# A change to a kernel

A Trainium2 kernel in raw Bass. Each change is traced through the code before it is run; then its result is given, and at the end why.

## The inputs

From the reference program:

~~~python
kernel_name = 'mk_seq_preln_d1_jaxref_r4_d73c2d'
_drawn_inputs = setup_inputs
def setup_inputs(seed: int=0):
    np.random.seed(seed)
    _w = jnp.asarray
    def _L0_attn_setup():
        import jax, jax.numpy as jnp
        import numpy as np
        D_MODEL = 256
        NUM_HEADS = 16
        B, S = (1, 1024)
        key = jax.random.key(seed)
        kx, kq, kk, kv, ko = jax.random.split(key, 5)
        std = (1.0 / D_MODEL) ** 0.5
        def trunc(k):
            return std * jax.random.truncated_normal(k, -3.0, 3.0, (D_MODEL, D_MODEL), dtype=jnp.float32)
        return {'x': jax.random.normal(kx, (B, S, D_MODEL), dtype=jnp.float32), 'W_Q': trunc(kq), 'W_K': trunc(kk), 'W_V': trunc(kv), 'W_O': trunc(ko)}
    _L0_attn_in = _L0_attn_setup()
    def _L0_ffn_setup():
        import jax, jax.numpy as jnp
        import numpy as np
        HIDDEN = 256
        MOE_FF = 128
        SHARED_FF = 704
        NUM_EXPERTS = 16
        TOP_K = 2
        NORM_TOPK = True
        key = jax.random.key(seed)
        ks = jax.random.split(key, 8)
        s = 0.02
        return {'layer_input': jax.random.normal(ks[0], (1, 512, HIDDEN), dtype=jnp.float32), 'gate_w': jax.random.normal(ks[1], (NUM_EXPERTS, HIDDEN), dtype=jnp.float32) * s, 'w_gate_up': jax.random.normal(ks[2], (NUM_EXPERTS, HIDDEN, 2 * MOE_FF), dtype=jnp.float32) * s, 'w_down': jax.random.normal(ks[3], (NUM_EXPERTS, MOE_FF, HIDDEN), dtype=jnp.float32) * s, 'shared_w_gate': jax.random.normal(ks[4], (SHARED_FF, HIDDEN), dtype=jnp.float32) * s, 'shared_w_up': jax.random.normal(ks[5], (SHARED_FF, HIDDEN), dtype=jnp.float32) * s, 'shared_w_down': jax.random.normal(ks[6], (HIDDEN, SHARED_FF), dtype=jnp.float32) * s, 'shared_gate_w': jax.random.normal(ks[7], (1, HIDDEN), dtype=jnp.float32) * s}
    _L0_ffn_in = _L0_ffn_setup()
    _d = {'L0_attn_x': _L0_attn_in['x'], 'L0_attn_W_Q': _L0_attn_in['W_Q'], 'L0_attn_W_K': _L0_attn_in['W_K'], 'L0_attn_W_V': _L0_attn_in['W_V'], 'L0_attn_W_O': _L0_attn_in['W_O'], 'L0_ffn_gate_w': _L0_ffn_in['gate_w'], 'L0_ffn_w_gate_up': _L0_ffn_in['w_gate_up'], 'L0_ffn_w_down': _L0_ffn_in['w_down'], 'L0_ffn_shared_w_gate': _L0_ffn_in['shared_w_gate'], 'L0_ffn_shared_w_up': _L0_ffn_in['shared_w_up'], 'L0_ffn_shared_w_down': _L0_ffn_in['shared_w_down'], 'L0_ffn_shared_gate_w': _L0_ffn_in['shared_gate_w']}
    _x0 = _d['L0_attn_x']
    _d['L0_attn_x'] = jax.random.normal(jax.random.fold_in(jax.random.key(seed), 1), (8, 512, 256), dtype=_x0.dtype)
    del _x0
    return _d
def setup_inputs(seed=0):
    import zlib
    import numpy as np
    out = dict(_drawn_inputs(seed))
    spreads = {}
    factors = {'L0_ffn_gate_w': 7.261,
     'L0_ffn_w_gate_up': 6.734,
     'L0_ffn_w_down': 6.73,
     'L0_ffn_shared_w_gate': 4.117,
     'L0_ffn_shared_w_up': 4.06,
     'L0_ffn_shared_w_down': 4.078,
     'L0_ffn_shared_gate_w': 8.0}
    for name, (base, spread) in spreads.items():
        noise = np.random.default_rng([zlib.crc32(name.encode()), seed]).standard_normal(out[name].shape)
        drawn = base * np.exp(spread * noise) if base else spread * noise
        out[name] = jnp.asarray(drawn.astype(out[name].dtype))
    for name, factor in factors.items():
        out[name] = (out[name] * factor).astype(out[name].dtype)
    return out
~~~

## The kernel

This version passes the check below. Parts that the changes do not touch are left out, as marked.

~~~python
import concourse.bass as bass
from concourse import mybir
from contextlib import ExitStack
P = 128
B, S, D = 8, 512, 256
H, DH = 16, 16
DK = D // P
TB = S // P
NT = B * TB
HU = 8
GH = 4
UNITS = H // HU
GROUPS = HU // GH
STRIP = P // GH
E = 16
LOGITS = E + 1
EPS = 1e-5
NEG = -1.0e30
SCALE = float(DH) ** -0.5
HALVES = 2
SLOTS_U = HU // HALVES
PARTS = 4
ROWS = P // HALVES
PART_M = 3
BANK = 512
PAIRS = 5
PAIR = 2 * BANK
def block_of(head, kt):
    slot, half = divmod(head, HALVES)
    width = (TB - kt) * P
    if kt == 0:
        return slot, half * BANK, width
    if kt == 1:
        return 2 + slot, half * BANK, width
    if kt == 3:
        return 2 + slot, half * BANK + 3 * P, width
    return 4, half * BANK + slot * 2 * P, width
MAX_JOBS = []
for g in range(GROUPS):
    MAX_JOBS += [(qt, (2 * g + s,)) for qt in (3, 2) for s in range(2)] + [(1, (2 * g, 2 * g + 1))]
MAX_JOBS += [(0, (0, 1, 2, 3))]
MAX_SPLIT = [[0, 1, 2, 3, 4, 5], [5, 6, 7, 8, 9, 11]]
BANKS = 8
def phase_steps(it, u, with_max, with_scores, between):
    steps = []
    scored = (it - 1, 1) if u == 0 else (it, 0)
    for g in range(GROUPS):
        for p in range(PAIRS):
            if with_scores:
                steps.append(("S", (*scored, g, p)))
            if with_max:
                steps += [("max", (it, u, n, half)) for n in range(MAX_SPLIT[g][p], MAX_SPLIT[g][p + 1]) for half in range(HALVES)]
            steps += between.get((g, p), [])
    return steps
def steps_of_batch(it):
    before, this, after = it >= 1, it < B, it + 1 < B
    def only(condition, *steps):
        return list(steps) if condition else []
# ... lines 59 to 82 left out
BANKS_OF = {"S": HALVES, "PV": 1}
SPLIT_STEPS = ("xT", "Q", "K", "oTT")
class Schedule:
    def __init__(self):
        self.batches = [START_STEPS] + [steps_of_batch(it) for it in range(B + 1)]
        self.steps = [step for part in self.batches for step in part]
        self.place = {step: n for n, step in enumerate(self.steps)}
        assert len(self.place) == len(self.steps)
        self.banked = [(*step, n) for step in self.steps for n in range(BANKS_OF.get(step[0], step[0] in EMPTIED_BY))]
        self.banked_place = {step: n for n, step in enumerate(self.banked)}
# ... lines 93 to 106 left out
    def freed(self, kind, which, n=0):
        if kind == "S":
            b, u, g, p = which
            return "exp", HALVES * (PAIRS * (GROUPS * (UNITS * b + u) + g) + p) + n + 1
        if kind == "PV":
            return "copy", UNITS * GROUPS * which[0] + which[1] + 1
# ... lines 113 to 116 left out
def is_number(value, *which):
    return isinstance(value, int) and value in which
class Chain:
    def __init__(self, engine, sem):
        self.engine, self.sem, self.n = engine, sem, 0
    def step(self, instruction):
        instruction.then_inc(self.sem, 1)
        self.n += 1
    def wait(self):
        self.engine.wait_ge(self.sem, self.n)
class Ticks(Chain):
    def __init__(self, engine, sem, tiny):
        super().__init__(engine, sem)
        self.tiny = tiny
    def tick(self):
        if self.n:
            self.wait()
        self.step(self.tiny())
def exact_product(pe, out, stationary, moving, start, stop):
    (s_hi, s_lo), (m_hi, m_lo) = stationary, moving
    pe.matmul(out, s_hi, m_hi, start=start, stop=False)
    pe.matmul(out, s_hi, m_lo, start=False, stop=False)
    return pe.matmul(out, s_lo, m_hi, start=False, stop=stop)
def build_attention(nc, ctx, ident, stacks, projected, w_lo, x, wq, wk, wv, wo, gates, shared_up, shared_down, logits_all, top, index,
                    qk_dram, x1_dram, xn2_dram, xg_dram):
    f32, f32r, bf16 = mybir.dt.float32, mybir.dt.float32r, mybir.dt.bfloat16
    ALU, ACT, AX = mybir.AluOpType, mybir.ActivationFunctionType, mybir.AxisListType
    def sb(name, shape, dt):
        return ctx.enter_context(nc.sbuf_tensor(name, shape, dt))
    def ps(name, shape):
        return ctx.enter_context(nc.psum_tensor(name, shape, f32))
    def sem(name):
# ... lines 149 to 156 stand in the diff
    xn = sb("xn", [P, TB, D], f32)
    xT_hi = sb("xT_hi", [P, DK, S], f32r)
    xT_lo = sb("xT_lo", [P, DK, S], f32r)
    even = stacks[:, :].rearrange("p (n s t) -> p n s t", n=2 * UNITS, s=SLOTS_U)
    qk = projected[:, :].rearrange("p (u op part t) -> p u op part t", u=UNITS, op=2, part=2)
    qk_sb = [qk[:, u] for u in range(UNITS)]
    q_st = [[even[:, 2 * u], sb(f"q_st{u}", [P, SLOTS_U, S], f32r)] for u in range(UNITS)]
    k_st = [[even[:, 2 * u + 1], sb(f"k_st{u}", [P, SLOTS_U, S], f32r)] for u in range(UNITS)]
    up_parts, down_parts, stage, xn_f, _ = ffn_views(stacks, projected, w_lo)
    chunks = []
    for src, (hi, lo) in ((shared_up, up_parts), (shared_down, down_parts)):
        width = FF if src is shared_up else EW
        for first in range(0, src.shape[1], width):
            cols = slice(first, first + width)
            chunks.append((src[:, cols], hi[:, cols], lo[:, cols]))
    assert len(chunks) == 6
    v_aug = [sb(f"v_aug{n}", [P, TB, H, STRIP], f32) for n in range(2)]
    probs = sb("probs", [P, GROUPS, PAIRS * PAIR], f32)
    wstage = probs[:, 0, 0:4 * DK * D].rearrange("p (n k d) -> p n k d", n=4, k=DK)
    const_rows = probs[0:P // PARTS, 1, 0:2 * SLOTS_U * S].rearrange("p (op n) -> p op n", op=2)
    neg_max = [sb(f"neg_max{u}", [P, TB, HU], f32) for u in range(UNITS)]
    max_row = [sb(f"max_row{u}", [HU, S], f32r) for u in range(UNITS)]
    o_raw = sb("o_raw", [P, 2, S], f32)
    inverse = sb("inverse", [P, TB, GH], f32)
    o_tok = sb("o_tok", [P, TB, D], f32)
    oT_hi, oT_lo = sb("oT_hi", [P, DK, S], f32r), sb("oT_lo", [P, DK, S], f32r)
    x1 = sb("x1", [P, TB, D], f32)
    xn2 = sb("xn2", [P, TB, D], f32)
    x2T = sb("x2T", [P, DK, S], f32)
    stats = [sb(f"stats{n}", [P, TB, 6], f32) for n in range(2)]
    mean_var = [sb(f"mean_var{n}", [P, TB, 2], f32) for n in range(2)]
    rstd = [sb(f"rstd{n}", [P, TB], f32) for n in range(2)]
    pool_scratch, dve_scratch = sb("pool_scratch", [1, 1], f32), sb("dve_scratch", [1, 1], f32)
    ps_w = ps("ps_w", [P, BANKS, BANK])
    weights_in, gates_in = [sem(f"weights_in{n}") for n in range(4)], sem("gates_in")
    w_hi_made, w_lo_made = sem("w_hi_made"), sem("w_lo_made")
    zeros_made, rows_made, const_rows_out = sem("zeros_made"), sem("rows_made"), sem("const_rows_out")
    zero_rows_out = sem("zero_rows_out")
    x_in, xres_in = sem("x_in"), sem("xres_in")
    moments_done = [sem(f"moments_done{n}") for n in range(2)]
    rstd_done, xn_done, xn2_done = sem("rstd_done"), sem("xn_done"), sem("xn2_done")
    work_ready = sem("work_ready")
    freed = {"act": sem("freed_by_act"), "dve": sem("freed_by_dve")}
    hi_done = sem("hi_done")
    stack_out = sem("stack_out")
    stack_in = [sem(f"stack_in{u}") for u in range(UNITS)]
    max_row_in = [sem(f"max_row_in{u}") for u in range(UNITS)]
    scores_ready, exp_done, mask_done = sem("scores_ready"), sem("exp_done"), sem("mask_done")
    pv_done, o_copied = sem("pv_done"), sem("o_copied")
    emptied = {**freed, "exp": exp_done, "copy": o_copied}
    x1_out, xn2_out = sem("x1_out"), sem("xn2_out")
    shared_in, shared_hi, shared_lo = [sem("shared_in0"), sem("shared_in1")], sem("shared_hi"), sem("shared_lo")
    first_in = sem("first_in")
    dve_chain, pool_chain, dve_ticks, pool_ticks = (sem(n) for n in ("dve_chain", "pool_chain", "dve_ticks", "pool_ticks"))
    x_v = x.rearrange("b (t p) d -> b p t d", p=P)
    x1_v = x1_dram.rearrange("(b t p) d -> b p t d", b=B, p=P)
    xn2_v = xn2_dram.rearrange("(b t p) d -> b p t d", b=B, p=P)
# ... lines 214 to 220 left out
    def rows_ready(b):
        return 16 * HALVES * (b + 1)
    def weight_view(tile, n, u):
        cols = tile[:, u * P:(u + 1) * P]
        return cols.rearrange("p (h d s) -> p h d s", h=HALVES, d=DH) if n < 2 else cols
    def weight_source(n, k, u):
        cols = wstage[:, n, k, u * P:(u + 1) * P]
        return cols.rearrange("p (s h d) -> p h d s", h=HALVES, d=DH) if n < 2 else cols
    block = ctx.enter_context(nc.Block())
    @block.sync
    def _(sp):
        def stack_out_of_sbuf(b, u):
# ... lines 233 to 235 left out
            for op, parts in enumerate((Q_PARTS, K_PARTS)):
                rows = qk_dram[u, op].rearrange("(hd n) s t -> hd s n t", n=PARTS)
                for n, part in enumerate(parts):
                    sp.dma_start(rows[:, :, n, :], qk_sb[u][:, op, part].bitcast(f32)).then_inc(stack_out, 16)
        def stack_back(b, u):
            sp.wait_ge(stack_out, 16 * WRITES_U * (UNITS * b + u + 1))
            if b == 0 and u == 0:
                sp.wait_ge(const_rows_out, 32 * UNITS)
            if b >= 2:
                sp.wait_ge(scores_ready, GROUPS * PAIRS * (UNITS * (b - 2) + u + 1))
            for op, dst in enumerate((q_st[u][b % 2], k_st[u][b % 2])):
                sp.dma_start(dst[:, :, :].bitcast(f32), qk_dram[u, op]).then_inc(stack_in[u], 16)
        def max_rows(b, u):
            sp.wait_ge(freed["act"], plan.freed("mT", (b, u))[1])
            for half in range(HALVES):
                row = half * ROWS + PART_M
                sp.dma_start(q_st[u][b % 2][row:row + 1].bitcast(f32).rearrange("o s t -> o (s t)"),
                             max_row[u][half * SLOTS_U:(half + 1) * SLOTS_U, :].bitcast(f32)).then_inc(max_row_in[u], 16)
        def zero_rows(n):
            if n == 0:
                sp.wait_ge(zeros_made, 1)
            sp.dma_start(xg_dram[n * 4:(n + 1) * 4].rearrange("t p d -> p t d"), zeros[:, :].unsqueeze(1).to_broadcast([P, 4, D])).then_inc(zero_rows_out, 16)
        def shared_weights(n):
            src, hi, _ = chunks[n]
            if n == 0:
                sp.wait_ge(scores_ready, GROUPS * PAIRS * UNITS * (B - 1))
                sp.wait_ge(stack_out, 16 * WRITES_U * UNITS * B)
# ... lines 263 to 305 left out
        for n, w in enumerate((wq, wk, wv, wo)):
# ... lines 307 to 309 left out
        for u in range(UNITS):
# ... lines 311 to 314 left out
        for u in range(UNITS):
# ... lines 316 to 324 left out
    def _(pool):
        chain = Chain(pool, pool_chain)
        ticks = Ticks(pool, pool_ticks, lambda: pool.tensor_tensor(out=pool_scratch[:, 0:1], in0=minus_half[0:1, 0:1],
                                                                   in1=minus_half[0:1, 0:1], op=ALU.add))
        def layer_norm(n, source, target, apply=True):
            mv = mean_var[n]
            chain.step(pool.tensor_scalar(out=rstd[n][:, :], in0=mv[:, :, 1], scalar1=EPS, scalar2=None, op0=ALU.add))
            chain.wait()
# ... lines 333 to 336 left out
            chain.step(power)
            chain.wait()
            ticks.tick()
            for t in range(TB):
                out = pool.tensor_scalar(out=target[:, t, :], in0=source[:, t, :], scalar1=mv[:, t, 0:1],
                                         scalar2=rstd[n][:, t:t + 1], op0=ALU.subtract, op1=ALU.mult)
            return out
        def masks(b, group):
            G, g = b * UNITS * GROUPS + group, group % GROUPS
            for p in range(PAIRS):
                pool.wait_ge(exp_done, HALVES * (PAIRS * G + p + 1))
                ticks.tick()
                v = probs[:, g, p * PAIR:(p + 1) * PAIR]
                for first_col, step, number in [[(0, BANK, 2)], [(0, BANK, 2), (3 * P, BANK, 2)], [(0, 2 * P, 4)]][(p >= 2) + (p >= 4)]:
                    diagonal = v.rearrange("p (k n) -> p k n", n=step)[:, :, first_col:first_col + P]
                    masked = pool.affine_select(out=diagonal, in_=diagonal, compare_op=ALU.is_ge, fill=0.0, base=0,
                                                pattern=[[0, number], [1, P]], channel_multiplier=-1)
                masked.then_inc(mask_done, 1)
        def norm_x(b):
            pool.wait_ge(moments_done[0], b + 1)
            ticks.tick()
            pool.wait_ge(work_ready, plan.upto("ready", "xT", (b - 1, 1)))
            layer_norm(0, xb, xn).then_inc(xn_done, 1)
        def norm_x1(b):
            pool.wait_ge(moments_done[1], b + 1)
            if b:
                pool.wait_ge(xn2_out, 16 * b)
                pool.wait_ge(work_ready, plan.upto("ready", "x2T", (b - 1, 1)))
            ticks.tick()
            if b < B - 1:
                layer_norm(1, x1, xn2).then_inc(xn2_done, 1)
            else:
# ... lines 369 to 382 stand in the diff
        pool.memset(const_rows[:, 0], 0.0).then_inc(rows_made, 1)
        pool.memset(const_rows[:, 1], 1.0).then_inc(rows_made, 1)
        for n in range(2):
            chain.step(pool.memset(v_aug[n][:, :, :, DH:STRIP], 1.0))
        pool.memset(zeros[:, :], 0.0).then_inc(zeros_made, 1)
        def shared_lower(n):
            _, hi, lo = chunks[n]
            pool.wait_ge(shared_hi, n + 1)
            pool.tensor_tensor(out=lo, in0=stage[:, n % 2, 0:hi.shape[1]], in1=hi.bitcast(f32), op=ALU.subtract).then_inc(shared_lo, 1)
        for it in range(B + 1):
            if it + 1 < B:
                norm_x(it + 1)
            if it >= 1:
                masks(it - 1, 2)
                masks(it - 1, 3)
            if it < B:
                masks(it, 0)
            if it >= 1:
                norm_x1(it - 1)
            if it == B - 1:
                shared_lower(0)
                shared_lower(1)
            if it < B:
                masks(it, 1)
            if it == B - 1:
                shared_lower(2)
                shared_lower(3)
        shared_lower(4)
        shared_lower(5)
    @block.scalar
    def _(act):
        def split_weights(n):
            act.wait_ge(weights_in[n], 16)
            for k in range(DK):
                for u in range(UNITS):
                    act.activation(weight_view(w_hi[:, n, k], n, u), weight_source(n, k, u), ACT.Copy).then_inc(w_hi_made, 1)
        def step(kind, which):
            if kind in EMPTIED_BY and kind not in ("max", "oT", "O", "L"):
                act.wait_ge(work_ready, plan.upto("ready", kind, which))
                bank = ps_w[:, plan.bank(kind, which), :]
            if kind == "xT":
                act.activation(xT_hi[:, which[1], :], bank, ACT.Copy).then_inc(hi_done, 1)
            elif kind == "Q":
                if which[0]:
                    act.wait_ge(stack_out, 16 * WRITES_U * (UNITS * (which[0] - 1) + which[1] + 1))
                act.activation(qk_sb[which[1]][:, 0, 0, :], bank, ACT.Copy, scale=SCALE).then_inc(hi_done, 1)
            elif kind == "K":
                act.activation(qk_sb[which[1]][:, 1, 0, :], bank, ACT.Copy).then_inc(hi_done, 1)
            elif kind == "oTT":
                act.activation(oT_hi[:, which[1], :], bank, ACT.Copy).then_inc(hi_done, 1)
            elif kind == "mT":
                b, u = which
                if b:
                    act.wait_ge(max_row_in[u], rows_ready(b - 1))
                act.activation(max_row[u][:, :], bank[0:HU, :], ACT.Copy).then_inc(freed["act"], 1)
            elif kind == "V":
                b, n = which
                act.activation(v_aug[b % 2][:, 2 * n:2 * n + 2, :, 0:DH], bank.rearrange("p (t h d) -> p t h d", t=2, h=H), ACT.Copy)\
                   .then_inc(freed["act"], 1)
            elif kind == "x2T":
                act.activation(x2T[:, which[1], :], bank, ACT.Copy).then_inc(freed["act"], 1)
            elif kind == "S":
                b, u, g, p = which
                G = GROUPS * (UNITS * b + u) + g
                if p == 0 and G >= GROUPS:
                    act.wait_ge(pv_done, G - GROUPS + 1)
                act.wait_ge(scores_ready, PAIRS * G + p + 1)
                for half in range(HALVES):
                    act.activation(probs[:, g, p * PAIR + half * BANK:p * PAIR + (half + 1) * BANK],
                                   ps_w[:, plan.bank(kind, which, half), :], ACT.Exp).then_inc(exp_done, 1)
            elif kind == "PV":
                b, group = which
                G = UNITS * GROUPS * b + group
                act.wait_ge(pv_done, G + 1)
                if G >= 2:
                    act.wait_ge(work_ready, plan.upto("ready", "oT", ((G - 2) // (UNITS * GROUPS), (G - 2) % (UNITS * GROUPS))))
                act.activation(o_raw[:, G % 2, :], ps_w[:, plan.bank(kind, which), :], ACT.Copy).then_inc(o_copied, 1)
            elif kind == "W":
                hi = chunks[which][1]
                act.wait_ge(shared_in[which % 2], 16 * (which // 2 + 1))
                act.activation(hi, stage[:, which % 2, 0:hi.shape[1]], ACT.Copy).then_inc(shared_hi, 1)
        for n in range(4):
            split_weights(n)
        for part in plan.batches:
            for kind, which in part:
                step(kind, which)
    @block.vector
    def _(dve):
        ticks = Ticks(dve, dve_ticks, lambda: dve.memset(dve_scratch[:, :], 0.0))
        chain = Chain(dve, dve_chain)
# ... lines 473 to 477 left out
        def moments(n, source):
            for t in range(TB):
                chain.step(dve.bn_stats(out=stats[n][:, t, :], in_=source[:, t, :]))
            chain.wait()
# ... lines 482 to 489 left out
        def step(kind, which):
            if kind in ("max", "oT", "O", "L"):
                dve.wait_ge(work_ready, plan.upto("ready", kind, which))
# ... lines 493 to 501 left out
            elif kind == "max":
                b, u, n, half = which
                qt, heads = MAX_JOBS[n]
                width, first = (qt + 1) * P, half * SLOTS_U + heads[0]
                dve.tensor_reduce(out=neg_max[u][:, qt, first:first + len(heads)],
                                  in_=bank[:, 0:len(heads) * width].rearrange("p (h n) -> p h n", h=len(heads)),
                                  axis=AX.X, op=ALU.max, negate=True).then_inc(freed["dve"], 1)
            elif kind == "oT":
                dve.wait_ge(freed["dve"], plan.before("dve", kind, which))
                v = bank.rearrange("p (t h c) -> p t h c", t=TB, h=GH)
                chain.step(dve.reciprocal(inverse[:, :, :], v[:, :, :, DH]))
                chain.wait()
                head = which[1] * GH
                dve.tensor_tensor(out=o_tok[:, :, head * DH:(head + GH) * DH].rearrange("p t (h d) -> p t h d", h=GH), in0=v[:, :, :, 0:DH],
                                  in1=inverse[:, :, :].unsqueeze(3).to_broadcast([P, TB, GH, DH]), op=ALU.mult).then_inc(freed["dve"], 1)
# ... lines 517 to 535 left out
            elif kind == "R":
                dve.wait_ge(freed["dve"], plan.freed("L", (which, 1))[1])
                for t in range(which * TB, (which + 1) * TB):
                    chain.step(dve.max(out=top[:, t, :], in_=logits_all[:, t, 0:E]))
                chain.wait()
                for t in range(which * TB, (which + 1) * TB):
                    chain.step(dve.max_index(out=index[:, t, :], in_max=top[:, t, :], in_values=logits_all[:, t, 0:E]))
        def split_weights(n):
            for k in range(DK):
                for u in range(UNITS):
                    dve.wait_ge(w_hi_made, (n * DK + k) * UNITS + u + 1)
                    dve.tensor_tensor(out=weight_view(w_lo[:, n, k], n, u), in0=weight_source(n, k, u),
                                      in1=weight_view(w_hi[:, n, k], n, u).bitcast(f32), op=ALU.subtract).then_inc(w_lo_made, 1)
        step("moments_x", 0)
# ... lines 550 to 555 left out
        for kind, which in START_STEPS[1:]:
            step(kind, which)
        for part in plan.batches[1:]:
            for kind, which in part:
                step(kind, which)
    @block.tensor
    def _(pe):
        def bank_for(kind, which, n=0):
            if (earlier := plan.bank_before(kind, which, n)) is not None:
                pe.wait_ge(emptied[earlier[0]], earlier[1])
            return ps_w[:, plan.bank(kind, which, n), :]
        def transposed(kind, which, source):
            out, k = bank_for(kind, which), which[1]
            for t in range(TB):
                made = pe.transpose(out[:, t * P:(t + 1) * P], source[:, t, k * P:(k + 1) * P], ident[:, :])
            made.then_inc(work_ready, 1)
        def project_qk(kind, which):
            out, n, u = bank_for(kind, which), ("Q", "K").index(kind), which[1]
            cols = slice(u * P, (u + 1) * P)
            for k in range(DK):
                made = exact_product(pe, out, (w_hi[:, n, k, cols], w_lo[:, n, k, cols]), (xT_hi[:, k, :], xT_lo[:, k, :]),
                                     start=k == 0, stop=k == DK - 1)
            made.then_inc(work_ready, 1)
        def project_tokens(kind, which, parts, n):
            out = bank_for(kind, which)
            for t in (2 * which[1], 2 * which[1] + 1):
                for k in range(DK):
                    made = exact_product(pe, out[:, (t % 2) * D:(t % 2 + 1) * D], tuple(v[:, k, t * P:(t + 1) * P] for v in parts),
                                         (w_hi[:, n, k, :], w_lo[:, n, k, :]), start=k == 0, stop=k == DK - 1)
            made.then_inc(work_ready, 1)
        def max_pair(b, u, n):
            qt, heads = MAX_JOBS[n]
            width = (qt + 1) * P
            outs = [bank_for("max", (b, u, n, half)) for half in range(HALVES)]
            if n == 0:
                pe.wait_ge(stack_in[u], stacks_ready(b))
            for i, slot in enumerate(heads):
                for half in range(HALVES):
# ... lines 594 to 603 stand in the diff
                pe.wait_ge(max_row_in[u], rows_ready(b))
            for kt in range(TB):
                for hh in range(GH):
                    pair, col, width = block_of(hh, kt)
                    if pair == p:
                        slot, half = divmod(g * GH + hh, HALVES)
                        rows = slice(half * ROWS, (half + 1) * ROWS)
                        made = pe.matmul(outs[half][:, col % BANK:col % BANK + width], k_st[u][b % 2][rows, slot, kt * P:(kt + 1) * P],
                                         q_st[u][b % 2][rows, slot, kt * P:S], start=True, stop=True)
            made.then_inc(scores_ready, 1)
        def p_v(b, group):
            G, g = UNITS * GROUPS * b + group, group % GROUPS
            out = bank_for("PV", (b, group))
            pe.wait_ge(mask_done, PAIRS * (G + 1))
            for kt in range(TB):
                for hh in range(GH):
                    pair, col, width = block_of(hh, kt)
                    made = pe.matmul(out[hh * STRIP:(hh + 1) * STRIP, kt * P:S], v_aug[b % 2][:, kt, group * GH + hh, :],
                                     probs[:, g, pair * PAIR + col:pair * PAIR + col + width], start=kt == 0, stop=kt == TB - 1)
            made.then_inc(pv_done, 1)
        def max_rows(b, u):
            out = bank_for("mT", (b, u))
            pe.wait_ge(freed["dve"], plan.freed("max", (b, u, len(MAX_JOBS) - 1, HALVES - 1))[1])
            for t in range(TB):
                made = pe.transpose(out[0:HU, t * P:(t + 1) * P], neg_max[u][:, t, :], ident[:, :])
            made.then_inc(work_ready, 1)
        def step(kind, which):
            if kind == "xT":
                if which[1] == 0:
                    pe.wait_ge(xn_done, which[0] + 1)
                transposed(kind, which, xn)
# ... lines 635 to 638 left out
            elif kind == "S":
# ... lines 640 to 645 left out
            elif kind == "V":
                project_tokens(kind, which, (xT_hi, xT_lo), 2)
            elif kind == "PV":
                b, group = which
                if group == 0:
                    pe.wait_ge(freed["act"], plan.freed("V", (b, 1))[1])
                p_v(b, group)
            elif kind == "oT":
                G = UNITS * GROUPS * which[0] + which[1]
                out = bank_for(kind, which)
                pe.wait_ge(o_copied, G + 1)
                for t in range(TB):
                    made = pe.transpose(out[:, t * P:(t + 1) * P], o_raw[:, G % 2, t * P:(t + 1) * P], ident[:, :])
                made.then_inc(work_ready, 1)
            elif kind == "oTT":
                if which[1] == 0:
                    pe.wait_ge(freed["dve"], plan.freed("oT", (which[0], 3))[1])
                transposed(kind, which, o_tok)
            elif kind == "O":
                if which[1] == 0:
                    pe.wait_ge(freed["dve"], plan.freed("oTT", (which[0], 1))[1])
                project_tokens(kind, which, (oT_hi, oT_lo), 3)
            elif kind == "x2T":
                if which[1] == 0:
                    pe.wait_ge(xn2_done, which[0] + 1)
                transposed(kind, which, xn2)
            elif kind == "L":
                if which[1] == 0:
                    pe.wait_ge(freed["act"], plan.freed("x2T", (which[0], 1))[1])
                out = bank_for(kind, which)
                for t in (2 * which[1], 2 * which[1] + 1):
                    for k in range(DK):
# ... lines 678 to 684 stand in the diff
            if (kind, which) == ("V", (0, 0)):
                pe.wait_ge(w_lo_made, 4 * DK * UNITS)
            step(kind, which)
        for part in plan.batches[1:]:
            for kind, which in part:
                step(kind, which)
FF = 704
FT = (FF + P - 1) // P
FF_LAST = FF - (FT - 1) * P
F = 128
EW = DK * 2 * F + D
UP_COLS, DOWN_COLS = DK * 2 * FF, FT * D
MOE_TILES = (2 * B * S + E * (P - 1)) // P
MOE_TILES += -MOE_TILES % 4
MOE_TILES += -MOE_TILES % 8
TILE_PAIRS = MOE_TILES // 2
FOUR = 4
assert TILE_PAIRS % FOUR == 0
X_BANK, UP_BANK, H_BANK, Y_BANK = 0, 2, 4, 6
RANK_BANK, COUNT_BANK = 6, 7
RANK_READ = 4
SLOTS = MOE_TILES * P
FIRST = 4
PARITY = B // 2
EXPERTS_FROM = [0, 0, 5, 10, 16]
TILES_BESIDE = {4: (0, 1, 1, 1, 1, 1, 2), 5: (1, 1, 1, 1, 1, 1, 1), 6: (1, 1, 1, 1, 1, 1, 1), 7: (1, 1, 1, 1, 1, 1, 1)}
assert sum(sum(v) for v in TILES_BESIDE.values()) == NT - TB
def tiles_beside(b, j):
    counts = [n for batch in range(FIRST, B) for n in TILES_BESIDE[batch]]
    first = sum(counts[:7 * (b - FIRST) + j])
    return range(first, first + TILES_BESIDE[b][j])
def ffn_views(stacks, projected, w_lo):
    up_hi, up_lo, down_hi = stacks[:, 0:UP_COLS], stacks[:, UP_COLS:2 * UP_COLS], stacks[:, 2 * UP_COLS:2 * UP_COLS + DOWN_COLS]
    down_lo = w_lo[:, 0:3].rearrange("p n k d -> p (n k d)")
    stage, rows, others = (projected[:, a:b].bitcast(mybir.dt.float32)
                           for a, b in ((0, 2 * EW), (2 * EW, 2 * EW + TB * D), (2 * EW + TB * D, 2 * EW + 2 * TB * D)))
    return ((up_hi, up_lo), (down_hi, down_lo), stage.rearrange("p (two n) -> p two n", two=2),
            rows.rearrange("p (t d) -> p t d", t=TB), others.rearrange("p (t d) -> p t d", t=TB))
def build_ffn(nc, ctx, stacks, projected, w_lo, logits_all, top, index, slots, experts_of_four, weight, gate, x1_dram, xn2_dram, xg_dram, yg_dram, y1_dram,
              ident, experts, out):
    f32, f32r, bf16 = mybir.dt.float32, mybir.dt.float32r, mybir.dt.bfloat16
    ALU, ACT, AX = mybir.AluOpType, mybir.ActivationFunctionType, mybir.AxisListType
    def sb(name, shape, dt=f32):
        return ctx.enter_context(nc.sbuf_tensor(name, shape, dt))
# ... lines 729 to 732 left out
    places, first = {}, 2 * EW + 2 * TB * D
    for name, size in (("iota_e", E), ("iota_t", MOE_TILES), ("index_f", NT * 2), ("args", 2 * NT), ("exps", 2 * NT), ("total", E),
                       ("tiles_f", E), ("tiles_to", E), ("tiles_from", E), ("base", E), ("slot_f", 2 * NT), ("expert_f", MOE_TILES)):
        places[name] = projected[:, first:first + size].bitcast(f32)
        first += size
    iota_e, iota_t, total, tiles_f, tiles_to, tiles_from, base, expert_f = (
        places[n] for n in ("iota_e", "iota_t", "total", "tiles_f", "tiles_to", "tiles_from", "base", "expert_f"))
# ... lines 740 to 743 left out
    xT_hi = stacks[:, 2 * UP_COLS + DOWN_COLS:2 * UP_COLS + DOWN_COLS + DK * S].rearrange("p (k t) -> p k t", k=DK)
    xT_lo = sb("xT_lo_f", [P, DK, S], f32r)
    silu, h = sb("silu", [P, 2, S]), sb("h", [P, 2, S])
    h_hi, h_lo = sb("h_hi", [P, FT, S], f32r), sb("h_lo", [P, FT, S], f32r)
# ... lines 748 to 783 left out
    rows = lambda d: d.rearrange("(b t p) d -> b p t d", p=P, t=TB)
    x1_v, xn2_v, y1_v = rows(x1_dram), rows(xn2_dram), rows(y1_dram)
# ... lines 786 to 790 left out
    def two_halves(ahead, first_half, between, second_half):
        for start, end, half in ((0, FIRST, first_half), (FIRST, B, second_half)):
# ... lines 793 to 796 left out
            for b in range(start, end):
                half(b, b < end - 1)
# ... lines 799 to 803 left out
    def expert(e, part, lo, hi):
        return ex[:, e, part, lo:hi] if isinstance(e, int) else ex[:, bass.ds(e, 1), part, lo:hi].rearrange("p o n -> p (o n)")
    def width(j):
# ... lines 807 to 809 left out
    def _(sp):
# ... lines 811 to 863 left out
        def second_half(b, more):
# ... lines 865 to 882 left out
            else:
                for first in range(0, TB, 2):
                    sp.wait_ge(y_done, TB * b + first + 2)
                    sp.dma_start(item(out_v, b)[:, first:first + 2], x1[:, first:first + 2, :]).then_inc(x1_left, 16)
# ... lines 887 to 893 left out
    def _(pool):
        xg_rows, yg_rows = (v.rearrange("n p d -> (n p) d") for v in (xg_dram, yg_dram))
        pool.iota(iota_e[:, :], pattern=[[1, E]], base=0, channel_multiplier=0, allow_small_or_imprecise_dtypes=True).then_inc(consts_done, 1)
        pool.iota(iota_t[:, :], pattern=[[1, MOE_TILES]], base=0, channel_multiplier=0, allow_small_or_imprecise_dtypes=True).then_inc(consts_done, 1)
# ... lines 898 to 900 left out
        pool.affine_select(out=earlier[:, :], in_=earlier[:, :], compare_op=ALU.is_gt, fill=0.0, base=0,
                           pattern=[[1, P]], channel_multiplier=-1).then_inc(consts_done, 1)
# ... lines 903 to 923 left out
    def _(act):
# ... lines 925 to 928 left out
        def shared(b, more, beside=None):
            for j in range(FT + 1):
                n = b * FT + j
                if j < FT:
                    act.wait_ge(up_ready, n + 1)
                    act.wait_ge(h_done, n - 1 if j else n)
                    act.activation(silu[0:width(j), j % 2, :], ps[0:width(j), 2 + 2 * (j % 2), :], ACT.Silu).then_inc(silu_done, 1)
                if j > 0:
# ... lines 937 to 939 left out
                    act.activation(h_hi[0:width(j - 1), j - 1, :], h[0:width(j - 1), (j - 1) % 2, :], ACT.Copy).then_inc(h_hi_done, 1)
# ... lines 941 to 993 left out
    def _(dve):
        chain = Chain(dve, routing_steps)
        def do(instruction):
            chain.step(instruction)
            chain.wait()
# ... lines 999 to 1001 left out
        def choices():
            do(dve.tensor_copy(index_f[:, :, :], index[:, :, 0:2]))
            dve.wait_ge(consts_done, 5)
            for c in range(2):
                chain.step(dve.tensor_tensor(out=hot[:, c], in0=iota_e[:, :].unsqueeze(1).to_broadcast([P, NT, E]),
                                             in1=index_f[:, :, c].unsqueeze(2).to_broadcast([P, NT, E]), op=ALU.is_equal))
            chain.wait()
            dve.tensor_tensor(out=both[:, :, :], in0=hot[:, 0], in1=hot[:, 1], op=ALU.add).then_inc(choices_ready, 1)
        def weights():
# ... lines 1011 to 1013 left out
            chain.step(dve.tensor_copy(weight[:, 0, :], args[:, 0, :]))
            chain.step(dve.tensor_tensor(out=weight[:, 1, :], in0=exps[:, 0, :], in1=args[:, 0, :], op=ALU.mult))
            chain.step(dve.tensor_copy(gate[:, :], args[:, 1, :]))
        def places_in_expert():
            dve.wait_ge(counts_ready, 1)
            chain.step(dve.tensor_copy(rank, ps[:, RANK_BANK, :].rearrange("p (t e) -> p t e", t=NT)))
            dve.tensor_copy(counts, ps[:, COUNT_BANK, :].rearrange("p (t e) -> p e t", t=NT)).then_inc(counts_left, 1)
            dve.wait_ge(counts_left, 1)
            chain.wait()
# ... lines 1023 to 1025 left out
        def differences():
            chain.step(dve.tensor_tensor(out=excl, in0=incl, in1=counts, op=ALU.subtract))
            do(dve.tensor_reduce(out=total[:, :], in_=counts, axis=AX.X, op=ALU.add))
        def tiles_of_experts():
# ... lines 1030 to 1034 left out
            do(dve.scalar_tensor_tensor(out=base[:, :], in0=tiles_from[:, :], scalar=float(P), in1=excl[:, :, 0], op0=ALU.mult, op1=ALU.subtract))
        def slots_of_tokens():
            do(dve.tensor_tensor(out=excl, in0=excl, in1=base[:, :].unsqueeze(2).to_broadcast([P, E, NT]), op=ALU.add))
            do(dve.tensor_tensor(out=slot_of, in0=rank, in1=excl.rearrange("p e t -> p t e"), op=ALU.add))
        def chosen_slots():
            for c in range(2):
                chain.step(dve.tensor_tensor(out=hot[:, c], in0=hot[:, c], in1=slot_of, op=ALU.mult))
        def slots_as_numbers():
            chain.wait()
            for c in range(2):
                chain.step(dve.tensor_reduce(out=slot_f[:, c, :], in_=hot[:, c], axis=AX.X, op=ALU.add))
            chain.wait()
            dve.tensor_copy(slots[:, :, :], slot_f[:, :, :]).then_inc(slots_ready, 1)
        def experts_of_tiles():
            some = MOE_TILES // 2
            for first in (0, some):
                do(dve.tensor_tensor(out=passed, in0=iota_t[:, first:first + some].unsqueeze(2).to_broadcast([P, some, E]),
                                     in1=tiles_to[:, :].unsqueeze(1).to_broadcast([P, some, E]), op=ALU.is_ge))
                do(dve.tensor_reduce(out=expert_f[:, first:first + some], in_=passed, axis=AX.X, op=ALU.add))
# ... lines 1054 to 1077 left out
        def shared(b, more, beside):
            for j in range(FT + 1):
                n = b * FT + j
                if j < FT:
# ... lines 1082 to 1085 left out
                    dve.tensor_tensor(out=h[0:width(j), j % 2, :], in0=up, in1=silu[0:width(j), j % 2, :], op=ALU.mult).then_inc(h_done, 1)
                if j > 0:
                    dve.wait_ge(h_hi_done, n)
                    dve.tensor_tensor(out=h_lo[0:width(j - 1), j - 1, :], in0=h[0:width(j - 1), (j - 1) % 2, :],
                                      in1=h_hi[0:width(j - 1), j - 1, :].bitcast(f32), op=ALU.subtract).then_inc(h_split, 1)
# ... lines 1091 to 1184 left out
    def _(pe):
        def transpose_xn(b, ks=range(DK)):
# ... lines 1187 to 1189 left out
            for k in ks:
                if b == FIRST:
                    pe.wait_ge(m_xT_split, TILE_PAIRS - DK + k + 1)
                for t in range(TB):
                    last = pe.transpose(ps[:, k, t * P:(t + 1) * P], xn[:, t, k * P:(k + 1) * P], ident[:, :])
# ... lines 1195 to 1201 left out
        def shared(b, more):
            pe.wait_ge(xT_split, (b + 1) * DK)
            for j in range(FT):
                pe.wait_ge(h_done, b * FT + max(j - 1, 0))
                for i in range(2 if j < FT - 1 else 1):
                    col = (2 * j + i) * P
                    for k in range(DK):
                        at = slice(k * 2 * FF + col, k * 2 * FF + col + P)
# ... lines 1210 to 1222 left out
            for j in range(FT):
                pe.wait_ge(h_split, b * FT + j + 1)
                for t in range(TB):
                    last = exact_product(pe, ps[:, 6 + t // 2, (t % 2) * D:(t % 2 + 1) * D],
                                         tuple(v[0:width(j), j, t * P:(t + 1) * P] for v in (h_hi, h_lo)),
                                         tuple(v[0:width(j), j * D:(j + 1) * D] for v in (down_hi, down_lo)),
# ... lines 1229 to 1234 left out
        def transpose_x(q, n):
# ... lines 1236 to 1241 left out
            for i in range(2 * DK):
                t, k = divmod(i, DK)
                last = pe.transpose(ps[:, X_BANK + n % 2, i * P:(i + 1) * P], xg[:, n, t, k * P:(k + 1) * P], ident[:, :])
            last.then_inc(m_xT, 1)
        def gate_and_up(q, n, chosen):
            pe.wait_ge(m_xT_split, q + 1)
            for i in range(2 * DK):
                t, k = divmod(i, DK)
                last = exact_product(pe, ps[:, UP_BANK + n % 2, t * 2 * F:(t + 1) * 2 * F],
                                     tuple(v[:, n % 2, i * P:(i + 1) * P] for v in (xgT_hi, xgT_lo)),
                                     tuple(expert(chosen[t], part, k * 2 * F, (k + 1) * 2 * F) for part in range(2)),
                                     start=k == 0, stop=k == DK - 1)
            last.then_inc(m_up, 1)
        def transpose_h(q, n):
            pe.wait_ge(m_h, q + 1)
            for t in range(2):
                last = pe.transpose(ps[:, H_BANK + n % 2, t * P:(t + 1) * P], h_e[:, n % 2, t, :], ident[:, :])
            last.then_inc(m_hT, 1)
        def project_down(q, n, chosen):
# ... lines 1261 to 1263 left out
            for t in range(2):
                last = exact_product(pe, ps[:, Y_BANK + n % 2, t * D:(t + 1) * D],
                                     tuple(v[:, n % 2, t * P:(t + 1) * P] for v in (hT_hi, hT_lo)),
                                     tuple(expert(chosen[t], part, DK * 2 * F, EW) for part in range(2)), start=True, stop=True)
# ... lines 1268 to 1299 left out
def block_program(nc, x, wq, wk, wv, wo, gates, shared_up, shared_down, experts, out):
    f32, i32 = mybir.dt.float32, mybir.dt.int32
    dram = lambda name, shape: nc.dram_tensor(name, shape, f32).ap()
    x1_dram, xn2_dram, y1_dram = (dram(n, [B * S, D]) for n in ("x1_dram", "xn2_dram", "y1_dram"))
    qk_dram = dram("qk_dram", [UNITS, 2, P, SLOTS_U, S])
    xg_dram, yg_dram = (dram(n, [MOE_TILES, P, D]) for n in ("xg_dram", "yg_dram"))
    with ExitStack() as whole:
        sb = lambda name, shape, dt: whole.enter_context(nc.sbuf_tensor(name, shape, dt))
# ... lines 1308 to 1310 left out
        ident = sb("ident", [P, P], f32)
        top, index = sb("top", [P, NT, 8], f32), sb("index", [P, NT, 8], mybir.dt.uint32)
        stacks, projected = sb("stacks", [P, 2 * UNITS * SLOTS_U * S], mybir.dt.float32r), sb("projected", [P, UNITS * 4 * S], mybir.dt.float32r)
        w_lo = sb("w_lo", [P, 4, DK, D], mybir.dt.float32r)
        with ExitStack() as ctx:
            build_attention(nc, ctx, ident, stacks, projected, w_lo, x, wq, wk, wv, wo, gates, shared_up, shared_down, logits_all, top, index,
                            qk_dram, x1_dram, xn2_dram, xg_dram)
        with ExitStack() as ctx:
            build_ffn(nc, ctx, stacks, projected, w_lo, logits_all, top, index, slots, experts_of_four, weight, gate, x1_dram, xn2_dram, xg_dram, yg_dram, y1_dram,
                      ident, experts, out)
def kernel(L0_attn_x, L0_attn_W_Q, L0_attn_W_K, L0_attn_W_V, L0_attn_W_O, L0_ffn_gate_w, L0_ffn_w_gate_up, L0_ffn_w_down,
# ... lines 1322 to 1342 left out
    out = nc.dram_tensor("out", (B, S, D), mybir.dt.float32, kind="ExternalOutput").ap()
# ... lines 1344 to 1346 left out
~~~

## The check

Each version is built for the chip and then run in the instruction-level simulator with its race detector on. The run must end, and the outputs must be finite and agree with the reference within bounds. A version can fail by a data race, a semaphore race, a deadlock, NaN or inf, wrong values, a read of memory that it has not written, or a refusal by the build. The simulator fills memory that was never written with NaN and refuses most reads of bytes that still belong to an earlier tile.

## Change 1, to the kernel above

~~~diff
--- before.py
+++ after.py
@@ -149,8 +149,8 @@
         return ctx.enter_context(nc.semaphore(name))
     w_hi = sb("w_hi", [P, 4, DK, D], f32r)
     gates_sb = sb("gates_sb", [P, DK, LOGITS], f32)
-    ident16 = sb("ident16", [P, P], bf16)
-    mask16 = sb("mask16", [P, P], bf16)
+    ident_rows = sb("ident_rows", [P, HALVES, P], bf16)
+    mask_rows = sb("mask_rows", [P, HALVES, P], bf16)
     minus_half = sb("minus_half", [P, TB], f32)
     zeros = sb("zeros", [P, D], f32)
     xb = sb("xb", [P, TB, D], f32)
@@ -369,14 +369,15 @@
                 layer_norm(1, x1, xn2, apply=False)
         chain.step(pool.memset(minus_half[:, :], -0.5))
         chain.step(pool.memset(ident[:, :], 0.0))
-        chain.step(pool.memset(ident16[:, :], 0.0))
-        chain.step(pool.memset(mask16[:, :], 0.0))
+        chain.step(pool.memset(ident_rows[:, :, :], 0.0))
+        chain.step(pool.memset(mask_rows[:, :, :], 0.0))
         chain.wait()
-        for m in (ident, ident16):
-            chain.step(pool.affine_select(out=m[:, :], in_=m[:, :], compare_op=ALU.not_equal, fill=1.0, base=0,
-                                          pattern=[[-1, P]], channel_multiplier=1))
-        chain.step(pool.affine_select(out=mask16[:, :], in_=mask16[:, :], compare_op=ALU.is_ge, fill=NEG, base=0,
+        chain.step(pool.affine_select(out=ident[:, :], in_=ident[:, :], compare_op=ALU.not_equal, fill=1.0, base=0,
                                       pattern=[[-1, P]], channel_multiplier=1))
+        for m, compare, fill in ((ident_rows, ALU.not_equal, 1.0), (mask_rows, ALU.is_ge, NEG)):
+            for rows, queries, base in ((slice(0, ROWS), 0, 0), (slice(0, ROWS), 1, ROWS), (slice(ROWS, P), 0, 0), (slice(ROWS, P), 1, ROWS)):
+                chain.step(pool.affine_select(out=m[rows, queries, :], in_=m[rows, queries, :], compare_op=compare, fill=fill, base=base,
+                                              pattern=[[-1, P]], channel_multiplier=1))
         pool.wait_ge(moments_done[0], 1)
         ticks.tick()
         layer_norm(0, xb, xn, apply=False)
@@ -594,10 +595,16 @@
                     rows = slice(half * ROWS, (half + 1) * ROWS)
                     pe.matmul(outs[half][:, i * width:(i + 1) * width], q_st[u][b % 2][rows, slot, qt * P:(qt + 1) * P],
                               k_st[u][b % 2][rows, slot, 0:width], start=i == 0, stop=False)
-            for out in outs:
-                blocks = out[:, 0:len(heads) * width].rearrange("p (h n) -> p h n", h=len(heads))[:, :, width - P:width]
-                pe.matmul(blocks, ident16[:, :], mask16[:, :].unsqueeze(1).to_broadcast([P, len(heads), P]), start=False, stop=True)\
-                  .then_inc(work_ready, 1)
+            for queries in range(HALVES):
+                first = queries * ROWS
+                for half, out in enumerate(outs):
+                    rows = slice(half * ROWS, (half + 1) * ROWS)
+                    blocks = out[:, 0:len(heads) * width].rearrange("p (h n) -> p h n", h=len(heads))[:, :, width - P + first:width]
+                    made = pe.matmul(blocks, ident_rows[rows, queries, :],
+                                     mask_rows[rows, queries, first:P].unsqueeze(1).to_broadcast([ROWS, len(heads), P - first]),
+                                     start=False, stop=queries == HALVES - 1)
+                    if queries == HALVES - 1:
+                        made.then_inc(work_ready, 1)
         def score_pair(b, u, g, p):
             outs = [bank_for("S", (b, u, g, p), half) for half in range(HALVES)]
             if g == 0 and p == 0:
@@ -678,7 +685,7 @@
                         made = pe.matmul(out[:, (t % 2) * LOGITS:(t % 2 + 1) * LOGITS], x2T[:, k, t * P:(t + 1) * P], gates_sb[:, k, :],
                                          start=k == 0, stop=k == DK - 1)
                 made.then_inc(work_ready, 1)
-        pe.wait_ge(pool_chain, 7)
+        pe.wait_ge(pool_chain, 13)
         pe.wait_ge(w_lo_made, 2 * DK * UNITS)
         pe.wait_ge(gates_in, 16)
         for kind, which in START_STEPS:
~~~

### Trace

1. The diff, hunk by hunk.
   - Hunk 1: `ident16`, `mask16` `[P, P]` bf16 become `ident_rows`, `mask_rows` `[P, HALVES, P]` bf16 in SBUF.
   - Hunk 2: Pool memsets of the new tiles; one affine_select for `ident`; eight on the half-partition slices of the two new tiles. Semaphore `pool_chain`.
   - Hunk 3: `max_pair` replaces one K=128 mask matmul per bank by two K=64 matmuls per bank, the second over 64 columns of each block. PSUM banks of kind "max", semaphore `work_ready`.
   - Hunk 4: PE waits `pool_chain` for 13 instead of 7.

2. Space. Each tile grows from 256 to 512 bytes per partition, 512 bytes in all. The full total cannot be formed because some allocations are left out. The growth is small, so nothing printed shows an overflow.

3. Does 13 match the chain? Old count: memsets minus_half, ident, ident16, mask16 make 4; two affine_selects and one more make 7. New: 4 memsets, 1 for `ident`, then 2 × 4 = 8, so 13. The later `chain.step(pool.memset(v_aug...))` and `layer_norm(0, xb, xn, apply=False)` steps come after. Inside layer_norm the first step makes 14.

4. Can the count reach 13 before all the thirteenth instructions finish? Step 14 is rstd's tensor_scalar, issued after `pool.wait_ge(moments_done[0], 1)` and `ticks.tick()`. In the old code the same shape held: 7 steps, then the tick, then step 8. The tick's `self.wait()` applies only when `self.n` is nonzero, and it waits on `pool_ticks`, not on the chain. Pool's queue is in order, and completion counts come from each instruction. An increment by step 14 ahead of step 13 would require out-of-order completion on Pool; the skill page on PSUM calls its queue strict FIFO, and the page on GPSIMD has instruction completion joined over all cores. The arrangement before and after differs only in the number of earlier steps, all on one engine. The wait inside layer_norm, `chain.wait()`, also uses `self.n`, so it becomes 14 by itself.

5. Does the memset reach the affine_selects before they read? `chain.wait()` after four memsets waits for 4, covering both new tiles. The eight selects write disjoint (rows, queries) regions: (0:64, 0), (0:64, 1), (64:128, 0), (64:128, 1). No select reads another's output, so shared bytes call for no wait between them.

6. What does each select write? The partition index in an affine_select could be local to the operand or absolute. `channel_multiplier=1`, pattern `[[-1, P]]`, value = base + p − j. The diff gives base 0 for queries 0 and base ROWS for queries 1 in both row halves, which presumes p counted from the operand's start. With local p in 0..63: ident_rows[rows, 0, j] is 1 where p = j, so query p. ident_rows[rows, 1, j] is 1 where j = p + 64. mask_rows[rows, 0, j] is NEG where p − j < 0, so j > p; mask_rows[rows, 1, j] is NEG where j > p + 64. Both halves of partitions hold the same table.

7. Is local p what the engine takes? The printed lines use affine_select elsewhere only on full-partition operands starting at 0. The Trainium skill does not say. A hardware channel number counted from the instruction's start partition fits the operand model: one start address plus an active channel count. If p were absolute, half 1 rows would have p in 64..127: ident_rows[64+r, 0, j] would be 1 at j = 64 + r and base 64 would give p + 64 ≥ 128, no match at all, so masks for odd-half heads would be wrong. Even then, the result is only the max used as a softmax shift: a shift with masked keys missing or included stays finite and mostly harmless in value. This is weighed in the last step.

8. Matmul arithmetic. out[m, n] += sum over k of ident_rows[k, q, m] · mask_rows[k, q, n]. Stationary `ident_rows[rows, queries, :]` is [64, 128], moving is [64, heads, P − first].
   - queries 0: row k gives 1 at m = k. Output rows 0..63 get mask row k over columns 0..127: NEG where j > k. Rows 64..127 get 0.
   - queries 1: first = 64; row k gives 1 at m = 64 + k. Moving columns 64..127 of the mask: NEG where j > 64 + k. Output rows 64..127 get it, rows 0..63 get 0. Columns 0..63 for these rows are all allowed keys (j ≤ 63 < m), so omitting them is right.
   - Every masked pair is covered once: m < 64 with j > m, and m ≥ 64 with j > m ≥ 64. 1.0 × NEG in bf16 is a value as before, and 0 × NEG is 0, finite.

9. Shapes of `blocks`. Job (3, one head): width 512, slice 384 + first : 512; queries 1 gives 448:512, 64 columns. Job (1, two heads): width 256, `[:, :, 192:256]`, two runs of 64. Job (0, four heads): width 128, `[:, :, 64:128]`, four runs. The moving broadcast is [64, heads, 64], matching. All lie in one 2 KiB bank.

10. Partition and row tile. `rows` starts at 0 or 64 with 64 rows, both stationary and moving alike. half 0 writes `outs[0]`, half 1 writes `outs[1]`, so each bank takes matmuls of one row tile only. Previously the K=128 mask matmul spanned both; now the row tile of each bank equals that of the q·k matmuls just above. So does a two-row-tile bank conflict arise? The half 0 bank is written only from rows 0..63 and the half 1 bank only from rows 64..127. No.

11. Are the outs different banks? `outs = [bank_for("max", (b, u, n, half)) ...]` returns one bank per banked step. The bank assignment lines are left out, but the score matmuls already require two concurrent accumulations there.

12. Flags. The first q·k in a bank has `start=i == 0` and the others false; with i = 1 at fresh columns whose bits are clear, it overwrites. The mask matmuls use start=False on columns already written by q·k, so they add. The stop flag for queries 0 is False and for queries 1 True. Before too, the matmul that wrote columns 0..383 for job (3, ...) had stop False. `tensor_reduce` reads such columns in both versions, and the skill says `last_mm` behaves as 0x0. The 64 columns per block that no matmul with stop True writes any more are of the same kind as columns 0..383.

13. Signals. `work_ready` must gain one per half. Old: one per `out`. New: at queries 1, for half 0 and half 1, two increments in the order of the banks. Sequence: q0h0, q0h1, q1h0 (+1), q1h1 (+1). Matmuls complete in program order by the TensorE page, so half 0's +1 follows all its writes. VectorE waits `plan.upto("ready", "max", (b,u,n,half))`, then reads `bank` of half 0 while PE writes q1h1 into the other bank: no collision.

14. PE's first use of the new tiles: `pe.wait_ge(pool_chain, 13)` precedes START_STEPS and every batch. Other users of `ident16` or `mask16` in printed lines: none. A local name `rows` inside the Pool loop is rebound, as is `base` as loop variables; `norm_x` and the masks do not read them.

15. Dtypes: bf16 stationary and bf16 moving, as before; f32r for the q·k group in the same bank also as before. The stationary slice at partition 64 is aligned.

16. Weighing. Counts, coverage, row tiles and signals agree. The riskiest new access is the affine_select on partitions 64..127 with base 0; its result rests on the channel index counted from the operand's start. Even absolute counting would only leave future keys inside a row maximum, which is a shift that cancels between numerator and sum unless it is very far off. No race, hang or refusal follows from a printed line, so the forecast is a pass, with the mask access held by the disjoint slices and `pool_chain` at 13.

Verdict before the run: it passes the check (chance of passing: 88 in 100).

### Result

The version was refused by the build.

~~~text
AssertionError: ran out of SBUF while allocating tensor x2T (dt.float32[128, 2, 512]); need 4096B, have 4032B (base=225312, top=229344)
  line 1351, in kernel: block_program(nc, *args, out)
  line 1323, in block_program: build_attention(nc, ctx, ident, stacks, projected, w_lo, x, wq, wk, wv, wo, gates, shared_up, shared_down, logits_all, top, index,
  line 185, in build_attention: x2T = sb("x2T", [P, DK, S], f32)
  line 145, in sb: return ctx.enter_context(nc.sbuf_tensor(name, shape, dt))
~~~

## Trying a fix

The message stops at `x2T`: 2 × 512 × 4 = 4096 bytes per partition are needed, and 229344 − 225312 = 4032 are left. `ident_rows` and `mask_rows` each take 2 × 128 × 2 = 512 bytes where `ident16` and `mask16` took 256, so the change's two allocation lines raised the base by 512. Before it, 4544 bytes stood there. Giving back only the missing 64 would not do, since `stats`, `mean_var`, `rstd` and the scratch tiles follow. A repair must recover about 512. The two `max_row` tiles reserve 2048 bytes each on every partition and use only `HU` = 8. One tile holding them at partitions 0 and 32 frees 2048 and leaves the new mask arithmetic alone.

~~~diff
--- before.py
+++ after.py
@@ -176,5 +176,6 @@
     const_rows = probs[0:P // PARTS, 1, 0:2 * SLOTS_U * S].rearrange("p (op n) -> p op n", op=2)
     neg_max = [sb(f"neg_max{u}", [P, TB, HU], f32) for u in range(UNITS)]
-    max_row = [sb(f"max_row{u}", [HU, S], f32r) for u in range(UNITS)]
+    max_rows_sb = sb("max_rows_sb", [(UNITS - 1) * STRIP + HU, S], f32r)
+    max_row = [max_rows_sb[u * STRIP:u * STRIP + HU, :] for u in range(UNITS)]
     o_raw = sb("o_raw", [P, 2, S], f32)
     inverse = sb("inverse", [P, TB, GH], f32)
~~~

The base before `x2T` falls by 2048 to 223264, leaving 6080 bytes: enough for its 4096 and the small tiles after it. The two units keep disjoint partitions and their own `max_row_in` counts. The new risk is ScalarE reading PSUM partitions 0 to 7 and writing SBUF partitions 32 to 39, which starts on a quadrant. The half-partition masks, never yet run, could still hide a second fault. Chance of passing: 83 in 100.

The patched version failed with a data race.

~~~text
RaceCondition: Serialization hazard (Pool instruction with Q7 core 4 reading SBUF partitions 64-79 then Pool instruction with Q7 core 0 reading SBUF partitions 64-79): the earlier instruction is Pool instruction #10 and engine Pool is only synchronized with Pool instructions through #8 when the current instruction issues; two Q7 cores both reading, or both writing, the same 16 SBUF partitions at the same time can corrupt data and hang the Pool engine (seen on trn2 hardware). Make the Pool engine wait for the earlier instruction's completion before it issues the current one.
Earlier instruction:
I-412 :  PL TensorScalarAffineSelect out=[dt.float32@ident_set:[[128, 128], [1, 128]]] in=[R[Pool_val_1065353216_413], dt.float32@ident_set:[[128, 128], [1, 128]]] base=0 pattern=[[-1, 128]] channel_multiplier=1 compare_op=AluOpType.not_equal fill_value=nan  update:S[pool_chain]++1
[cut]
~~~

### A second try, on top of the first

The first fault is gone: the allocations fit, and the race detector now shows one that the refusal hid. The earlier instruction, #10, is the `ident` select on 128 partitions, where core 4 serves 64 to 79. The later instruction is cut; it is likely the first select on `slice(ROWS, P)`, whose operand starts at 64, so core 0 serves 64 to 79. Pool is synchronized only through #8, because the last `chain.wait()` covers the memsets alone. The change's half-partition slices set this off. Among the eight selects, each partition block keeps one core. The same slip recurs behind them: the first `tensor_scalar` of `layer_norm` spans 128 partitions again, and the tick does not wait on `pool_chain`. A `chain.wait()` on both sides of the loop supplies the order.

~~~diff
--- before.py
+++ after.py
@@ -376,8 +376,10 @@
         chain.step(pool.affine_select(out=ident[:, :], in_=ident[:, :], compare_op=ALU.not_equal, fill=1.0, base=0,
                                       pattern=[[-1, P]], channel_multiplier=1))
+        chain.wait()
         for m, compare, fill in ((ident_rows, ALU.not_equal, 1.0), (mask_rows, ALU.is_ge, NEG)):
             for rows, queries, base in ((slice(0, ROWS), 0, 0), (slice(0, ROWS), 1, ROWS), (slice(ROWS, P), 0, 0), (slice(ROWS, P), 1, ROWS)):
                 chain.step(pool.affine_select(out=m[rows, queries, :], in_=m[rows, queries, :], compare_op=compare, fill=fill, base=base,
                                               pattern=[[-1, P]], channel_multiplier=1))
+        chain.wait()
         pool.wait_ge(moments_done[0], 1)
         ticks.tick()
~~~

The waits ask for 5 and 13, counts that earlier Pool steps alone supply, so neither can block, and `pool_chain` still reaches 13 for PE. Each switch between 128-partition and half-partition operands is now ordered, and step 14 issues only after all thirteen. What remains unproved is the shifted `max_row` write and the row-tiled mask matmuls in `max_pair`, which have yet to run to the end; both look sound by the lines. Chance of passing: 86 in 100.

The patched version passed the check.

The pass confirms that the shared `max_row` tile frees enough space and that the two waits clear the race; the patched version was not run on a chip. The patch cures both faults and keeps all of the change. The first try's "about 512" overstated what had to be recovered: the lines need 64 + 296 = 360 bytes before padding. No run had only the first of the two waits, so the second is not proven alone to be needed.

## Why change 1 failed

Space is charged per partition: a tile of fewer partitions still reserves its bytes on all 128. Before the change 448 bytes remained behind `x2T`; the tiles printed there need 192 + 64 + 32 + 8 = 296 before padding, so growth by 512 could not fit.

The refusal hid a second fault. A Pool compute instruction counts its Q7 cores from the operand's start partition. An operand that starts at `ROWS` therefore gives a partition block to another core than a full operand does, and the Trainium skill's page "GPSIMD Engine Reference" says that consecutive Pool instructions are no barrier between cores. A wait on the earlier instruction's completion or an explicit drain orders the two. Before the change, the setup's printed Pool operands all started at partition 0, so each block kept its core.

On a chip. The build refuses this version, so no program exists and nothing reaches a chip.

The trace in hindsight. Step 2 went wrong: "The growth is small, so nothing printed shows an overflow." No slack was estimated. In the failing version the printed tiles up to `xn2` come to 205784 bytes; `x2T` and the tiles after it add 4392. With the 16 KiB scratch that the Trainium skill's SBUF page subtracts from 224 KiB, about 212,800 are usable, so about 2,600 remain for the left-out tiles. The uses imply `logits_all` 2176, `slots` 256, `weight` 256 and `gate` 128: 2816 in all, before `experts_of_four` and padding. Those four shapes are inferred, but they put the kernel at the edge.

Step 4's answer about the count holds: each core takes the Pool instructions in order and an instruction completes only when every core has done its share, so step 14 cannot count ahead of step 13. It stopped at the count and did not ask whether one core could start an instruction while another still ran an earlier one. Its sentence that the arrangement "differs only in the number of earlier steps" missed the new start partition. Step 5 was right that the eight selects share no bytes, and they need no wait among themselves, but it did not ask about the `ident` select before them or the `layer_norm` step behind them.

Step 7 took the partition index as local, and the masks rest on that. The pass alone does not prove it, since an absolute index would leave future keys in some row maxima, and the check might not show that. Step 16's fallback, that future keys in the row maximum would cancel, was never tested against the size of the scores. Its "No race, hang or refusal follows from a printed line" was false for the race, and for the refusal it repeated step 2's error. The count of 13 in step 3 holds, also in the patched version.

To carry over. When a change enlarges persistent SBUF tiles, even by 512 bytes, add up the bytes per partition, later tiles included, and charge a tile of 8 partitions as much as one of 128. When it changes the start partition of a Pool operand, recount which core serves each block, and put a wait on the earlier instruction's completion or an explicit drain wherever two different cores would both read, or both write, one block and nothing already orders the two.
